# A change to a kernel

A Trainium2 kernel in Tile. Each change is traced through the code before it is run; then its result is given, and at the end why.

## The inputs

From the reference program:

~~~python
kernel_name = 'mk_decoder_postln_d1_seqx_r4_1db7b8'
~~~

The reference program's inputs, by name, type and shape:

~~~text
x: float32 [8, 512, 256]
ctx_1024: float32 [8, 512, 256]
L0_attn_Wq: float32 [256, 256]
L0_attn_Wkv: float32 [256, 512]
L0_attn_q_g: float32 [16]
L0_attn_q_b: float32 [16]
L0_attn_k_g: float32 [16]
L0_attn_k_b: float32 [16]
L0_attn_Wwin: float32 [256, 32]
L0_attn_bwin: float32 [32]
L0_attn_Wout: float32 [256, 256]
L0_ffn_router_w: float32 [8, 256]
L0_ffn_expert_w1: float32 [8, 1024, 256]
L0_ffn_expert_w2: float32 [8, 256, 1024]
~~~

## The kernel

This version passes the check below.

~~~python
from contextlib import ExitStack
import concourse.bass as bass
import concourse.tile as tile
from concourse import mybir
from concourse.masks import make_causal_mask, make_identity
from concourse._compat import with_exitstack
F32 = mybir.dt.float32
AF = mybir.ActivationFunctionType
ALU = mybir.AluOpType
AX = mybir.AxisListType
PSUM = bass.MemoryType.PSUM
P = 128
L = 512
E = 256
KC = E // P
H = 16
D = E // H
W = 17
HALO = W // 2
T = L // P
NX = 8
FF = 1024
GB = 2
GT = GB * T
NEG = -3.0e38
EPS = 1e-5
@with_exitstack
def decoder_layer_kernel(
    ctx: ExitStack,
    tc: tile.TileContext,
    x: bass.AP,
    cx: bass.AP,
    wq: bass.AP,
    wkv: bass.AP,
    wwin: bass.AP,
    wout: bass.AP,
    gain: bass.AP,
    shift: bass.AP,
    bwin: bass.AP,
    rwt: bass.AP,
    w1: bass.AP,
    w2: bass.AP,
    out: bass.AP,
):
    nc = tc.nc
    B = x.shape[0]
    groups, b = [], 0
    while b < B:
        groups.append(range(b, min(b + (GB if b else 1), B)))
        b = groups[-1].stop
    cpool = ctx.enter_context(tc.tile_pool(name="const", bufs=1))
    gpool = ctx.enter_context(tc.tile_pool(name="group", bufs=2))
    apool = ctx.enter_context(tc.tile_pool(name="attn", bufs=1))
    spool = ctx.enter_context(tc.tile_pool(name="small", bufs=2))
    wpool = ctx.enter_context(tc.tile_pool(name="weights", bufs=3))
    hpool = ctx.enter_context(tc.tile_pool(name="hidden", bufs=9))
    ps_h = ctx.enter_context(tc.tile_pool(name="ps_h", bufs=2, space=PSUM))
    ps_o = ctx.enter_context(tc.tile_pool(name="ps_o", bufs=2, space=PSUM))
    ps_m = ctx.enter_context(tc.tile_pool(name="ps_m", bufs=4, space=PSUM))
    wall = cpool.tile([P, KC, 3 * E + 2 * H], F32, name="wall")
    nc.sync.dma_start(wall[:, :, 0:E], wq.rearrange("(k p) n -> p k n", p=P))
    nc.sync.dma_start(wall[:, :, E : 3 * E], wkv.rearrange("(k p) n -> p k n", p=P))
    nc.sync.dma_start(wall[:, :, 3 * E :], wwin.rearrange("(k p) n -> p k n", p=P))
    ident = cpool.tile([P, P], F32, name="ident")
    make_identity(nc, ident)
    causal = cpool.tile([P, P], F32, name="causal")
    make_causal_mask(nc, causal, mask_val=-1.0e10)
    eps = cpool.tile([P, 1], F32, name="eps")
    nc.gpsimd.memset(eps, EPS)
    pos = cpool.tile([P, W], F32, name="pos")
    nc.gpsimd.iota(
        pos, [[1, W]], base=-HALO, channel_multiplier=0, allow_small_or_imprecise_dtypes=True
    )
    rel = cpool.tile([P, W], F32, name="rel")
    nc.scalar.activation(rel, pos, AF.Abs)
    rank = cpool.tile([P, NX], F32, name="rank")
    nc.gpsimd.iota(
        rank, [[-1, NX]], base=NX, channel_multiplier=0, allow_small_or_imprecise_dtypes=True
    )
    khalo = cpool.tile([P, T + 2 * HALO, E], F32, name="khalo")
    vhalo = cpool.tile([P, T + 2 * HALO, E], F32, name="vhalo")
    nc.vector.memset(khalo, 0.0)
    nc.gpsimd.memset(vhalo, 0.0)
    gain_sb = cpool.tile([P, 2 * E], F32, name="gain_sb")
    shift_sb = cpool.tile([P, 2 * E], F32, name="shift_sb")
    bwin_sb = cpool.tile([P, 2 * H], F32, name="bwin_sb")
    wout_sb = cpool.tile([P, KC, E], F32, name="wout_sb")
    rwt_sb = cpool.tile([P, KC, NX], F32, name="rwt_sb")
    def load_rest():
        nc.sync.dma_start(bwin_sb, bwin.to_broadcast([P, 2 * H]))
        nc.sync.dma_start(gain_sb, gain.to_broadcast([P, 2 * E]))
        nc.sync.dma_start(shift_sb, shift.to_broadcast([P, 2 * E]))
        nc.sync.dma_start(wout_sb, wout.rearrange("(k p) n -> p k n", p=P))
        nc.sync.dma_start(rwt_sb, rwt.rearrange("(k p) n -> p k n", p=P))
    def transposed(dst, src, by_token):
        for kc in range(KC):
            pt = ps_m.tile([P, L], F32, tag="m", name="pt")
            for t in range(T):
                nc.tensor.transpose(
                    pt[:, t * P : (t + 1) * P], src[:, t, kc * P : (kc + 1) * P], ident
                )
            d = dst[:, kc, :]
            if by_token == "split":
                nc.scalar.copy(
                    d.rearrange("c (t p) -> c t p", t=T), pt.rearrange("c (p t) -> c t p", t=T)
                )
            elif by_token == "merge":
                nc.scalar.copy(
                    d.rearrange("c (p t) -> c p t", t=T), pt.rearrange("c (t p) -> c p t", t=T)
                )
            else:
                nc.scalar.copy(d, pt)
            yield
    def layernorm(a):
        st = spool.tile([P, T, nc.vector.BN_STATS_DIM], F32, tag="st", name="st")
        mv = spool.tile([P, T, nc.vector.BN_AGGR_DIM], F32, tag="mv", name="mv")
        for j in range(T):
            nc.vector.bn_stats(st[:, j, :], a[:, j, :])
            nc.vector.bn_aggr(mv[:, j, :], st[:, j, :])
        rs = spool.tile([P, T], F32, tag="rs", name="rs")
        nc.scalar.activation(rs, mv[:, :, 1], AF.Sqrt, bias=eps)
        nc.vector.reciprocal(rs, rs)
        for j in range(T):
            nc.vector.tensor_scalar(
                a[:, j, :], a[:, j, :], mv[:, j, 0:1], rs[:, j : j + 1], ALU.subtract, ALU.mult
            )
    def spread(halo):
        own = halo[:, HALO : HALO + T, :]
        for by in (-2, -1, 1, 2):
            at = HALO + by * T
            n = P - abs(by)
            cuts = [(0, n)] if n % 14 == 0 else [(0, n - 1), (n - 1, n)]
            for lo, hi in cuts:
                s, d = (lo, lo - by) if by < 0 else (lo + by, lo)
                nc.sync.dma_start(
                    halo[d : d + hi - lo, at : at + T, :], own[s : s + hi - lo, :, :]
                )
    def local_attention(xb):
        xT = apool.tile([P, KC, L], F32, tag="T", name="xT", bufs=3)
        yield from transposed(xT, xb, "split")
        qk = apool.tile([P, T, 2 * E], F32, tag="qk", name="qk")
        wp = spool.tile([P, T, 2 * H], F32, tag="wp", name="wp")
        var = spool.tile([P, T, 2 * H], F32, tag="var", name="var")
        for t in range(T):
            pa = ps_m.tile([P, 2 * E], F32, tag="m", name="pa")
            pb = ps_m.tile([P, E + 2 * H], F32, tag="m", name="pb")
            for kc in range(KC):
                lhs = xT[:, kc, t * P : (t + 1) * P]
                nc.tensor.matmul(
                    pa, lhs, wall[:, kc, 0 : 2 * E], start=(kc == 0), stop=(kc == KC - 1)
                )
            for kc in range(KC):
                lhs = xT[:, kc, t * P : (t + 1) * P]
                nc.tensor.matmul(
                    pb, lhs, wall[:, kc, 2 * E :], start=(kc == 0), stop=(kc == KC - 1)
                )
            nc.scalar.activation(qk[:, t, :], pa, AF.Silu)
            nc.scalar.activation(vhalo[:, HALO + t, :], pb[:, 0:E], AF.Silu)
            nc.vector.tensor_tensor(wp[:, t, :], pb[:, E:], bwin_sb, ALU.add)
            yield
        nc.scalar.activation(wp, wp, AF.Silu)
        spread(vhalo)
        yield
        for t in range(T):
            qt = qk[:, t, :].rearrange("p (h d) -> p h d", d=D)
            mean = spool.tile([P, 2 * H], F32, tag="mean", name="mean")
            nc.vector.tensor_reduce(mean, qt, AX.X, ALU.add)
            nc.vector.scalar_tensor_tensor(
                qt, mean[:, :, None].to_broadcast([P, 2 * H, D]), -1.0 / D, qt, ALU.mult, ALU.add
            )
            sq = apool.tile([P, 2 * E], F32, tag="sq", name="sq", bufs=2)
            nc.scalar.activation(sq, qk[:, t, :], AF.Square)
            nc.vector.tensor_reduce(
                var[:, t, :], sq.rearrange("p (h d) -> p h d", d=D), AX.X, ALU.add
            )
            yield
        nc.scalar.activation(var, var, AF.Sqrt, bias=eps, scale=1.0 / D)
        nc.vector.reciprocal(var, var)
        for t in range(T):
            qt = qk[:, t, :].rearrange("p (h d) -> p h d", d=D)
            nc.vector.tensor_tensor(
                qt, qt, var[:, t, :, None].to_broadcast([P, 2 * H, D]), ALU.mult
            )
            nc.gpsimd.tensor_tensor(qk[:, t, :], qk[:, t, :], gain_sb, ALU.mult)
            nc.gpsimd.tensor_tensor(
                khalo[:, HALO + t, :], qk[:, t, E:], shift_sb[:, E:], ALU.add
            )
            nc.gpsimd.tensor_tensor(
                qk[:, t, 0:E], qk[:, t, 0:E], shift_sb[:, 0:E], ALU.add
            )
            yield
        spread(khalo)
        nc.scalar.activation(wp, wp, AF.Sigmoid)
        width = spool.tile([P, T, H], F32, tag="width", name="width")
        sharp = spool.tile([P, T, H], F32, tag="sharp", name="sharp")
        nc.vector.tensor_scalar(width, wp[:, :, 0:H], float(HALO), 0.5, ALU.mult, ALU.add)
        nc.vector.tensor_scalar(sharp, wp[:, :, H:], 9.5, 0.5, ALU.mult, ALU.add)
        pen = apool.tile([P, T * H, W], F32, tag="s", name="pen", bufs=3)
        full = [P, T * H, W]
        nc.vector.tensor_tensor(
            pen,
            rel[:, None, :].to_broadcast(full),
            width.rearrange("p t h -> p (t h)")[:, :, None].to_broadcast(full),
            ALU.subtract,
        )
        nc.vector.tensor_tensor(
            pen, pen, sharp.rearrange("p t h -> p (t h)")[:, :, None].to_broadcast(full), ALU.mult
        )
        nc.scalar.activation(pen, pen, AF.Sigmoid)
        yield
        HH = H // 2
        C = HH * D
        s = apool.tile([P, T * H, W], F32, tag="s", name="s", bufs=3)
        for t in range(T):
            for c in range(2):
                prod = apool.tile([P, W, C], F32, tag="prod", name="prod", bufs=2)
                nc.vector.tensor_tensor(
                    prod,
                    khalo[:, t : t + W, c * C : (c + 1) * C],
                    qk[:, t, None, c * C : (c + 1) * C].to_broadcast([P, W, C]),
                    ALU.mult,
                )
                nc.vector.tensor_reduce(
                    s[:, t * H + c * HH : t * H + (c + 1) * HH, :],
                    prod.rearrange("p w (h d) -> p h w d", d=D),
                    AX.X,
                    ALU.add,
                )
                yield
        nc.vector.scalar_tensor_tensor(s, pen, -4.0e4, s, ALU.mult, ALU.add)
        top = spool.tile([P, T * H], F32, tag="top", name="top")
        nc.vector.tensor_reduce(top, s, AX.X, ALU.max)
        nc.vector.tensor_tensor(s, s, top[:, :, None].to_broadcast(full), ALU.subtract)
        nc.scalar.activation(s, s, AF.Exp, scale=0.25)
        den = spool.tile([P, T * H], F32, tag="den", name="den")
        nc.vector.tensor_reduce(den, s, AX.X, ALU.add)
        nc.vector.reciprocal(den, den)
        yield
        o = apool.tile([P, T, E], F32, tag="o", name="o")
        for t in range(T):
            for c in range(2):
                prod = apool.tile([P, W, C], F32, tag="prod", name="prod", bufs=2)
                a = s[:, t * H + c * HH : t * H + (c + 1) * HH, :]
                nc.vector.tensor_tensor(
                    prod.rearrange("p w (h d) -> p w h d", d=D),
                    vhalo[:, t : t + W, c * C : (c + 1) * C].rearrange(
                        "p w (h d) -> p w h d", d=D
                    ),
                    a.rearrange("p h w -> p w h")[:, :, :, None].to_broadcast([P, W, HH, D]),
                    ALU.mult,
                )
                nc.vector.tensor_reduce(
                    o[:, t, c * C : (c + 1) * C], prod.rearrange("p w c -> p c w"), AX.X, ALU.add
                )
                yield
        oh = o.rearrange("p t (h d) -> p (t h) d", d=D)
        nc.vector.tensor_tensor(
            oh, oh, den[:, :, None].to_broadcast([P, T * H, D]), ALU.mult
        )
        oT = apool.tile([P, KC, L], F32, tag="T", name="oT", bufs=3)
        yield from transposed(oT, o, "merge")
        for jj in range(T // 2):
            py = ps_m.tile([P, 2, E], F32, tag="m", name="py")
            for j in range(2):
                for kc in range(KC):
                    at = (2 * jj + j) * P
                    nc.tensor.matmul(
                        py[:, j, :],
                        oT[:, kc, at : at + P],
                        wout_sb[:, kc, :],
                        start=(kc == 0),
                        stop=(kc == KC - 1),
                    )
            y = spool.tile([P, 2, E], F32, tag="y", name="y", bufs=1)
            nc.scalar.activation(y, py, AF.Silu)
            xj = xb[:, 2 * jj : 2 * jj + 2, :]
            nc.vector.tensor_tensor(xj, xj, y, ALU.add)
            yield
        layernorm(xb)
        yield
    def cross_attention(xb, c):
        cT = apool.tile([P, KC, L], F32, tag="T", name="cT", bufs=3)
        yield from transposed(cT, c, "keep")
        xT = apool.tile([P, KC, L], F32, tag="T", name="x1T", bufs=3)
        yield from transposed(xT, xb, "keep")
        for j in range(T):
            n = (j + 1) * P
            ps = ps_m.tile([P, L], F32, tag="m", name="ps")
            for kc in range(KC):
                nc.tensor.matmul(
                    ps[:, :n],
                    xT[:, kc, j * P : n],
                    cT[:, kc, :n],
                    start=(kc == 0),
                    stop=(kc == KC - 1),
                )
            nc.vector.tensor_tensor(ps[:, j * P : n], ps[:, j * P : n], causal, ALU.add)
            top = spool.tile([P, 1], F32, tag="xtop", name="xtop")
            nc.vector.tensor_reduce(top, ps[:, :n], AX.X, ALU.max)
            nc.vector.tensor_scalar_mul(top, top, -1.0 / 16.0)
            pr = spool.tile([P, L], F32, tag="pr", name="pr")
            den = spool.tile([P, 1], F32, tag="xden", name="xden")
            nc.scalar.activation(
                pr[:, :n], ps[:, :n], AF.Exp, bias=top, scale=1.0 / 16.0, accum_out=den
            )
            nc.vector.reciprocal(den, den)
            pt = ps_m.tile([P, L], F32, tag="m", name="pt2")
            for i in range(j + 1):
                nc.tensor.transpose(
                    pt[:, i * P : (i + 1) * P], pr[:, i * P : (i + 1) * P], ident
                )
            prT = spool.tile([P, L], F32, tag="prT", name="prT")
            nc.scalar.copy(prT[:, :n], pt[:, :n])
            yield
            po = ps_m.tile([P, E], F32, tag="m", name="po")
            for i in range(j + 1):
                nc.tensor.matmul(
                    po, prT[:, i * P : (i + 1) * P], c[:, i, :], start=(i == 0), stop=(i == j)
                )
            nc.vector.scalar_tensor_tensor(
                xb[:, j, :], po, den, xb[:, j, :], ALU.mult, ALU.add
            )
            yield
        layernorm(xb)
        yield
    def route(xT, rw):
        pr = ps_m.tile([P, T, NX], F32, tag="m", name="pscore")
        for j in range(T):
            for kc in range(KC):
                nc.tensor.matmul(
                    pr[:, j, :],
                    xT[:, kc, j * P : (j + 1) * P],
                    rwt_sb[:, kc, :],
                    start=(kc == 0),
                    stop=(kc == KC - 1),
                )
        full = [P, T, NX]
        def small(name, shape):
            return spool.tile(shape, F32, tag=name, name=name)
        sc = small("sc", full)
        nc.vector.tensor_copy(sc, pr)
        hot, top = [], []
        for n in range(2):
            m = small(f"m{n}", [P, T])
            nc.vector.tensor_reduce(m, sc, AX.X, ALU.max)
            eq = small("eq", full)
            nc.vector.tensor_tensor(eq, sc, m[:, :, None].to_broadcast(full), ALU.is_equal)
            nc.vector.tensor_tensor(eq, eq, rank[:, None, :].to_broadcast(full), ALU.mult)
            first = small("first", [P, T])
            nc.vector.tensor_reduce(first, eq, AX.X, ALU.max)
            oh = small(f"oh{n}", full)
            nc.vector.tensor_tensor(oh, eq, first[:, :, None].to_broadcast(full), ALU.is_equal)
            if n == 0:
                nc.vector.scalar_tensor_tensor(sc, oh, NEG, sc, ALU.mult, ALU.add)
            hot.append(oh)
            top.append(m)
        ex = small("ex", [P, T])
        nc.vector.tensor_tensor(ex, top[1], top[0], ALU.subtract)
        nc.scalar.activation(ex, ex, AF.Exp)
        inv = small("inv", [P, T])
        nc.vector.tensor_scalar_add(inv, ex, 1.0)
        nc.vector.reciprocal(inv, inv)
        nc.vector.tensor_tensor(ex, ex, inv, ALU.mult)
        nc.vector.tensor_tensor(rw, hot[0], inv[:, :, None].to_broadcast(full), ALU.mult)
        nc.vector.tensor_tensor(
            hot[1], hot[1], ex[:, :, None].to_broadcast(full), ALU.mult
        )
        nc.vector.tensor_tensor(rw, rw, hot[1], ALU.add)
    def attend(group, acc, x2T, rw):
        for i, b in enumerate(group):
            xb = acc[:, i * T : (i + 1) * T, :]
            nc.sync.dma_start(xb, x[b].rearrange("(j p) c -> p j c", p=P))
            if b == 0:
                load_rest()
            c = apool.tile([P, T, E], F32, tag="ctx", name="c")
            nc.sync.dma_start(c, cx[b].rearrange("(j p) c -> p j c", p=P))
            yield from local_attention(xb)
            yield from cross_attention(xb, c)
            yield from transposed(x2T[:, :, i, :], xb, "keep")
            route(x2T[:, :, i, :], rw[:, i * T : (i + 1) * T, :])
            yield
    def experts(group, acc, x2T, rw):
        NF = FF // P
        for e in range(NX):
            w1s, w2s = [], []
            for hf in range(2):
                w1h = wpool.tile([P, KC, FF // 2], F32, tag="w1", name="w1h")
                nc.sync.dma_start(w1h, w1[e, hf])
                w1s.append(w1h)
            for hf in range(2):
                w2h = wpool.tile([P, NF // 2, E], F32, tag="w2", name="w2h")
                nc.sync.dma_start(w2h, w2[e, hf])
                w2s.append(w2h)
            for i, b in enumerate(group):
                hs = []
                for fc in range(NF):
                    hf, f = divmod(fc, NF // 2)
                    ph = ps_h.tile([P, L], F32, tag="h", name="ph")
                    for kc in range(KC):
                        nc.tensor.matmul(
                            ph,
                            w1s[hf][:, kc, f * P : (f + 1) * P],
                            x2T[:, kc, i, :],
                            start=(kc == 0),
                            stop=(kc == KC - 1),
                        )
                    h = hpool.tile([P, L], F32, tag="hid", name="h")
                    nc.scalar.activation(h, ph, AF.Gelu)
                    hs.append(h)
                    yield
                for j in range(T):
                    po = ps_o.tile([P, E], F32, tag="o", name="pf")
                    for fc in range(NF):
                        hf, f = divmod(fc, NF // 2)
                        nc.tensor.matmul(
                            po,
                            hs[fc][:, j * P : (j + 1) * P],
                            w2s[hf][:, f, :],
                            start=(fc == 0),
                            stop=(fc == NF - 1),
                        )
                    k = i * T + j
                    nc.vector.scalar_tensor_tensor(
                        acc[:, k, :], po, rw[:, k, e : e + 1], acc[:, k, :], ALU.mult, ALU.add
                    )
                    yield
                if e == NX - 1:
                    a = acc[:, i * T : (i + 1) * T, :]
                    layernorm(a)
                    nc.sync.dma_start(out[b].rearrange("(j p) c -> p j c", p=P), a)
    def group_tiles():
        acc = gpool.tile([P, GT, E], F32, tag="acc", name="acc")
        x2T = gpool.tile([P, KC, GB, L], F32, tag="x2T", name="x2T")
        rw = gpool.tile([P, GT, NX], F32, tag="rw", name="rw")
        return acc, x2T, rw
    cur = group_tiles()
    steps = sum(1 for _ in attend(groups[0], *cur))
    for n, group in enumerate(groups):
        after = groups[n + 1] if n + 1 < len(groups) else ()
        nxt = group_tiles() if after else None
        ahead = attend(after, *nxt) if after else iter(())
        per_step = steps * len(after) / (0.9 * NX * len(group) * (FF // P + T))
        owed = 0.0
        for _ in experts(group, *cur):
            owed += per_step
            while owed >= 1.0:
                next(ahead, None)
                owed -= 1.0
        for _ in ahead:
            pass
        cur = nxt
def kernel(**inputs):
    import numpy as np
    import concourse.bacc as _bacc
    import concourse.tile as _tile
    from concourse import mybir as _mybir
    from concourse.bass_utils import run_bass_kernel_spmd as _run
    a = {k: np.asarray(v) for k, v in inputs.items()}
    half = FF // 2
    given = {
        "x": a["x"],
        "ctx": a["ctx_1024"],
        "wq": a["L0_attn_Wq"],
        "wkv": a["L0_attn_Wkv"],
        "wwin": a["L0_attn_Wwin"],
        "wout": a["L0_attn_Wout"],
        "gain": np.concatenate([np.tile(a["L0_attn_q_g"], H), np.tile(a["L0_attn_k_g"], H)])[None],
        "shift": np.concatenate([np.tile(a["L0_attn_q_b"], H), np.tile(a["L0_attn_k_b"], H)])[None],
        "bwin": a["L0_attn_bwin"][None],
        "rwt": a["L0_ffn_router_w"].T,
        "w1": a["L0_ffn_expert_w1"].reshape(NX, 2, half, KC, P).transpose(0, 1, 4, 3, 2),
        "w2": a["L0_ffn_expert_w2"].reshape(NX, E, 2, half // P, P).transpose(0, 2, 4, 3, 1),
    }
    nc = _bacc.Bacc("TRN2", target_bir_lowering=False, num_devices=1)
    arrays, args = {}, []
    for name, v in given.items():
        v = np.ascontiguousarray(v)
        arrays[f"in_{name}_dram"] = v
        args.append(
            nc.dram_tensor(
                f"in_{name}_dram", v.shape, _mybir.dt.from_np(v.dtype), kind="ExternalInput"
            ).ap()
        )
    args.append(
        nc.dram_tensor("out_0_dram", a["x"].shape, F32, kind="ExternalOutput").ap()
    )
    with _tile.TileContext(nc) as tc:
        decoder_layer_kernel(tc, *args)
    r = _run(nc, [arrays], core_ids=[0])
    return r.results[0]["out_0_dram"]
~~~

## The check

Each version is built for the chip and then run in the instruction-level simulator with its race detector on. The run must end, and the outputs must be finite and agree with the reference within bounds. A version can fail by a data race, a semaphore race, a deadlock, NaN or inf, wrong values, a read of memory that it has not written, or a refusal by the build. The simulator fills memory that was never written with NaN and refuses most reads of bytes that still belong to an earlier tile. Tile gives a tile its slot at its first write; tiles of one tag take their slots in the order in which the code first writes them, while other ready work may be reordered; a deadlock over slots is found when the kernel is built.

## Change 1, to the kernel above

~~~diff
--- before.py
+++ after.py
@@ -20,8 +20,10 @@
 T = L // P
 NX = 8
 FF = 1024
-GB = 2
-GT = GB * T
+TS = 256
+SJ = TS // P
+ROW = E + 1 + NX
+I32 = mybir.dt.int32
 NEG = -3.0e38
 EPS = 1e-5
 @with_exitstack
@@ -44,16 +46,17 @@
 ):
     nc = tc.nc
     B = x.shape[0]
-    groups, b = [], 0
-    while b < B:
-        groups.append(range(b, min(b + (GB if b else 1), B)))
-        b = groups[-1].stop
+    N = B * L
+    tiles_max = (2 * N + NX * (TS - 1)) // TS
+    last = N // TS
     cpool = ctx.enter_context(tc.tile_pool(name="const", bufs=1))
-    gpool = ctx.enter_context(tc.tile_pool(name="group", bufs=2))
+    xpool = ctx.enter_context(tc.tile_pool(name="rows", bufs=2))
+    ypool = ctx.enter_context(tc.tile_pool(name="sorted", bufs=2))
+    dpool = ctx.enter_context(tc.tile_pool(name="dram", bufs=1, space=bass.MemoryType.DRAM))
     apool = ctx.enter_context(tc.tile_pool(name="attn", bufs=1))
     spool = ctx.enter_context(tc.tile_pool(name="small", bufs=2))
-    wpool = ctx.enter_context(tc.tile_pool(name="weights", bufs=3))
-    hpool = ctx.enter_context(tc.tile_pool(name="hidden", bufs=9))
+    wpool = ctx.enter_context(tc.tile_pool(name="weights", bufs=4))
+    hpool = ctx.enter_context(tc.tile_pool(name="hidden", bufs=5))
     ps_h = ctx.enter_context(tc.tile_pool(name="ps_h", bufs=2, space=PSUM))
     ps_o = ctx.enter_context(tc.tile_pool(name="ps_o", bufs=2, space=PSUM))
     ps_m = ctx.enter_context(tc.tile_pool(name="ps_m", bufs=4, space=PSUM))
@@ -77,6 +80,46 @@
     nc.gpsimd.iota(
         rank, [[-1, NX]], base=NX, channel_multiplier=0, allow_small_or_imprecise_dtypes=True
     )
+    before = cpool.tile([P, P], F32, name="before")
+    nc.gpsimd.memset(before, 1.0)
+    nc.gpsimd.affine_select(
+        before, before, [[1, P]], ALU.is_gt, 0.0, base=0, channel_multiplier=-1
+    )
+    ones = cpool.tile([P, P], F32, name="ones")
+    nc.gpsimd.memset(ones, 1.0)
+    expert = cpool.tile([P, NX], F32, name="expert")
+    nc.gpsimd.iota(
+        expert, [[1, NX]], base=0, channel_multiplier=0, allow_small_or_imprecise_dtypes=True
+    )
+    region = cpool.tile([P, NX], F32, name="region")
+    nc.gpsimd.iota(
+        region, [[N, NX]], base=0, channel_multiplier=0, allow_small_or_imprecise_dtypes=True
+    )
+    number = cpool.tile([P, tiles_max], F32, name="number")
+    nc.gpsimd.iota(
+        number, [[1, tiles_max]], base=0, channel_multiplier=0,
+        allow_small_or_imprecise_dtypes=True,
+    )
+    slot = cpool.tile([P, SJ], F32, name="slot")
+    nc.gpsimd.iota(
+        slot, [[P, SJ]], base=0, channel_multiplier=1, allow_small_or_imprecise_dtypes=True
+    )
+    nowhere = cpool.tile([P, SJ], F32, name="nowhere")
+    nc.gpsimd.iota(
+        nowhere, [[P, SJ]], base=N, channel_multiplier=1, allow_small_or_imprecise_dtypes=True
+    )
+    token = cpool.tile([P, B * T], F32, name="token")
+    nc.gpsimd.iota(
+        token, [[P, B * T]], base=0, channel_multiplier=1, allow_small_or_imprecise_dtypes=True
+    )
+    zero = cpool.tile([P, NX], F32, name="zero")
+    nc.gpsimd.memset(zero, 0.0)
+    count = cpool.tile([P, NX], F32, name="count")
+    nc.vector.tensor_copy(count, region)
+    done = cpool.tile([P, NX], F32, name="done")
+    nc.vector.memset(done, 0.0)
+    sorted_x = dpool.tile([NX * N + TS, ROW], F32, name="sorted_x")
+    total = dpool.tile([N + TS, E], F32, name="total")
     khalo = cpool.tile([P, T + 2 * HALO, E], F32, name="khalo")
     vhalo = cpool.tile([P, T + 2 * HALO, E], F32, name="vhalo")
     nc.vector.memset(khalo, 0.0)
@@ -323,7 +366,10 @@
             yield
         layernorm(xb)
         yield
-    def route(xT, rw):
+    def route(xr, b):
+        xb = xr[:, :, 0:E]
+        xT = apool.tile([P, KC, L], F32, tag="T", name="x2T", bufs=3)
+        yield from transposed(xT, xb, "keep")
         pr = ps_m.tile([P, T, NX], F32, tag="m", name="pscore")
         for j in range(T):
             for kc in range(KC):
@@ -335,8 +381,8 @@
                     stop=(kc == KC - 1),
                 )
         full = [P, T, NX]
-        def small(name, shape):
-            return spool.tile(shape, F32, tag=name, name=name)
+        def small(name, shape, dtype=F32):
+            return spool.tile(shape, dtype, tag=name, name=name)
         sc = small("sc", full)
         nc.vector.tensor_copy(sc, pr)
         hot, top = [], []
@@ -354,6 +400,26 @@
                 nc.vector.scalar_tensor_tensor(sc, oh, NEG, sc, ALU.mult, ALU.add)
             hot.append(oh)
             top.append(m)
+        both = small("both", full)
+        nc.vector.tensor_tensor(both, hot[0], hot[1], ALU.add)
+        yield
+        pp = ps_m.tile([P, 2, T * NX], F32, tag="m", name="pplace")
+        bothf = both.rearrange("p t e -> p (t e)")
+        nc.tensor.matmul(pp[:, 0, :], before, bothf, start=True, stop=True)
+        nc.tensor.matmul(pp[:, 1, :], ones, bothf, start=True, stop=True)
+        place = small("place", full)
+        for j in range(T):
+            js = slice(j * NX, (j + 1) * NX)
+            nc.vector.tensor_tensor(place[:, j, :], pp[:, 0, js], count, ALU.add)
+            nc.vector.tensor_tensor(count, pp[:, 1, js], count, ALU.add)
+        to = small("to", [P, 2, T], I32)
+        for n in range(2):
+            at = small("at", full)
+            nc.vector.tensor_tensor(at, place, hot[n], ALU.mult)
+            atr = small("atr", [P, T])
+            nc.vector.tensor_reduce(atr, at, AX.X, ALU.add)
+            nc.vector.tensor_copy(to[:, n, :], atr)
+        yield
         ex = small("ex", [P, T])
         nc.vector.tensor_tensor(ex, top[1], top[0], ALU.subtract)
         nc.scalar.activation(ex, ex, AF.Exp)
@@ -361,94 +427,196 @@
         nc.vector.tensor_scalar_add(inv, ex, 1.0)
         nc.vector.reciprocal(inv, inv)
         nc.vector.tensor_tensor(ex, ex, inv, ALU.mult)
+        rw = xr[:, :, E + 1 :]
         nc.vector.tensor_tensor(rw, hot[0], inv[:, :, None].to_broadcast(full), ALU.mult)
         nc.vector.tensor_tensor(
             hot[1], hot[1], ex[:, :, None].to_broadcast(full), ALU.mult
         )
         nc.vector.tensor_tensor(rw, rw, hot[1], ALU.add)
-    def attend(group, acc, x2T, rw):
-        for i, b in enumerate(group):
-            xb = acc[:, i * T : (i + 1) * T, :]
-            nc.sync.dma_start(xb, x[b].rearrange("(j p) c -> p j c", p=P))
-            if b == 0:
-                load_rest()
-            c = apool.tile([P, T, E], F32, tag="ctx", name="c")
-            nc.sync.dma_start(c, cx[b].rearrange("(j p) c -> p j c", p=P))
-            yield from local_attention(xb)
-            yield from cross_attention(xb, c)
-            yield from transposed(x2T[:, :, i, :], xb, "keep")
-            route(x2T[:, :, i, :], rw[:, i * T : (i + 1) * T, :])
-            yield
-    def experts(group, acc, x2T, rw):
-        NF = FF // P
-        for e in range(NX):
-            w1s, w2s = [], []
-            for hf in range(2):
-                w1h = wpool.tile([P, KC, FF // 2], F32, tag="w1", name="w1h")
-                nc.sync.dma_start(w1h, w1[e, hf])
-                w1s.append(w1h)
-            for hf in range(2):
-                w2h = wpool.tile([P, NF // 2, E], F32, tag="w2", name="w2h")
-                nc.sync.dma_start(w2h, w2[e, hf])
-                w2s.append(w2h)
-            for i, b in enumerate(group):
-                hs = []
-                for fc in range(NF):
-                    hf, f = divmod(fc, NF // 2)
-                    ph = ps_h.tile([P, L], F32, tag="h", name="ph")
-                    for kc in range(KC):
-                        nc.tensor.matmul(
-                            ph,
-                            w1s[hf][:, kc, f * P : (f + 1) * P],
-                            x2T[:, kc, i, :],
-                            start=(kc == 0),
-                            stop=(kc == KC - 1),
-                        )
-                    h = hpool.tile([P, L], F32, tag="hid", name="h")
-                    nc.scalar.activation(h, ph, AF.Gelu)
-                    hs.append(h)
-                    yield
-                for j in range(T):
-                    po = ps_o.tile([P, E], F32, tag="o", name="pf")
-                    for fc in range(NF):
-                        hf, f = divmod(fc, NF // 2)
-                        nc.tensor.matmul(
-                            po,
-                            hs[fc][:, j * P : (j + 1) * P],
-                            w2s[hf][:, f, :],
-                            start=(fc == 0),
-                            stop=(fc == NF - 1),
-                        )
-                    k = i * T + j
-                    nc.vector.scalar_tensor_tensor(
-                        acc[:, k, :], po, rw[:, k, e : e + 1], acc[:, k, :], ALU.mult, ALU.add
+        nc.vector.tensor_copy(xr[:, :, E], token[:, b * T : (b + 1) * T])
+        yield
+        nc.sync.dma_start(
+            total[b * L : (b + 1) * L, :].rearrange("(j p) c -> p j c", p=P), xb
+        )
+        for j in range(T):
+            for n in range(2):
+                nc.gpsimd.indirect_dma_start(
+                    out=sorted_x[:, :],
+                    out_offset=bass.IndirectOffsetOnAxis(ap=to[:, n, j : j + 1], axis=0),
+                    in_=xr[:, j, :],
+                    in_offset=None,
+                )
+        yield
+    def plan(m, all_of_it):
+        def small(name, shape, dtype=F32):
+            return spool.tile(shape, dtype, tag="p_" + name, name=name, bufs=1)
+        have = small("have", [P, NX])
+        nc.vector.tensor_tensor(have, count, region, ALU.subtract)
+        whole_i = small("whole_i", [P, NX], I32)
+        nc.vector.tensor_scalar_add(whole_i, have, float(TS - 1) if all_of_it else 0.0)
+        nc.vector.tensor_single_scalar(
+            whole_i, whole_i, TS.bit_length() - 1, op=ALU.arith_shift_right
+        )
+        whole = small("whole", [P, NX])
+        nc.vector.tensor_copy(whole, whole_i)
+        free = small("free", [P, NX])
+        nc.vector.tensor_tensor(free, whole, done, ALU.subtract)
+        upto = small("upto", [P, NX + 1])
+        nc.vector.memset(upto[:, 0:1], 0.0)
+        nc.vector.tensor_tensor_scan(upto[:, 1:], free, zero, 0.0, ALU.add, ALU.add)
+        full = [P, m, NX]
+        mine = spool.tile(full, F32, tag="mine", name="mine", bufs=2)
+        nc.vector.tensor_tensor(
+            mine[:, :, 1:],
+            upto[:, None, 1:NX].to_broadcast([P, m, NX - 1]),
+            number[:, 0:m, None].to_broadcast([P, m, NX - 1]),
+            ALU.is_le,
+        )
+        e = small("e", [P, m])
+        nc.vector.tensor_reduce(e, mine[:, :, 1:], AX.X, ALU.add)
+        nc.vector.tensor_tensor(
+            mine,
+            expert[:, None, :].to_broadcast(full),
+            e[:, :, None].to_broadcast(full),
+            ALU.is_equal,
+        )
+        start = small("start", [P, NX])
+        nc.vector.tensor_tensor(start, whole, upto[:, 1:], ALU.subtract)
+        pick = small("pick", full)
+        nc.vector.tensor_tensor(pick, mine, start[:, None, :].to_broadcast(full), ALU.mult)
+        at = small("at", [P, m])
+        nc.vector.tensor_reduce(at, pick, AX.X, ALU.add)
+        nc.vector.tensor_tensor(at, at, number[:, 0:m], ALU.add)
+        nc.vector.tensor_scalar(at, at, float(last), float(TS), ALU.min, ALU.mult)
+        nc.vector.tensor_tensor(pick, mine, have[:, None, :].to_broadcast(full), ALU.mult)
+        taken = spool.tile([P, m], F32, tag="taken", name="taken", bufs=2)
+        nc.vector.tensor_reduce(taken, pick, AX.X, ALU.add)
+        nc.vector.tensor_tensor(taken, taken, at, ALU.subtract)
+        where = spool.tile([P, 2, m], I32, tag="where", name="where", bufs=2)
+        nc.vector.tensor_copy(where[:, 0, :], e)
+        nc.vector.scalar_tensor_tensor(
+            where[:, 1, :], e, float(N), at, ALU.mult, ALU.add
+        )
+        nc.vector.tensor_scalar_min(upto, upto, float(m))
+        nc.vector.tensor_tensor(done, done, upto[:, 1:], ALU.add)
+        nc.vector.tensor_tensor(done, done, upto[:, 0:NX], ALU.subtract)
+        return mine, taken, where
+    def attend(b):
+        xr = xpool.tile([P, T, ROW], F32, tag="xr", name="xr")
+        xb = xr[:, :, 0:E]
+        nc.sync.dma_start(xb, x[b].rearrange("(j p) c -> p j c", p=P))
+        if b == 0:
+            load_rest()
+        c = apool.tile([P, T, E], F32, tag="ctx", name="c")
+        nc.sync.dma_start(c, cx[b].rearrange("(j p) c -> p j c", p=P))
+        yield from local_attention(xb)
+        yield from cross_attention(xb, c)
+        yield from route(xr, b)
+    def load_tile(tiles, i):
+        mine, taken, where = tiles
+        e = nc.sync.value_load(where[0:1, 0, i : i + 1], min_val=0, max_val=NX - 1)
+        at = nc.sync.value_load(where[0:1, 1, i : i + 1], min_val=0, max_val=NX * N)
+        xs = ypool.tile([P, SJ, ROW], F32, tag="xs", name="xs")
+        nc.sync.dma_start(
+            xs, sorted_x[bass.ds(at, TS), :].rearrange("(j p) c -> p j c", p=P)
+        )
+        w1s, w2s = [], []
+        for hf in range(2):
+            w1h = wpool.tile([P, KC, FF // 2], F32, tag="w1", name="w1h")
+            nc.sync.dma_start(
+                w1h, w1[bass.ds(e, 1), hf].rearrange("o p k f -> p (o k) f")
+            )
+            w1s.append(w1h)
+        for hf in range(2):
+            w2h = wpool.tile([P, FF // P // 2, E], F32, tag="w2", name="w2h")
+            nc.sync.dma_start(
+                w2h, w2[bass.ds(e, 1), hf].rearrange("o p f c -> p (o f) c")
+            )
+            w2s.append(w2h)
+        to = spool.tile([P, SJ], F32, tag="sto", name="sto")
+        nc.vector.scalar_tensor_tensor(
+            to, slot, taken[:, i : i + 1], nowhere, ALU.is_ge, ALU.mult
+        )
+        nc.vector.tensor_tensor(to, to, xs[:, :, E], ALU.max)
+        toi = spool.tile([P, SJ], I32, tag="toi", name="toi")
+        nc.vector.tensor_tensor(toi, to, nowhere, ALU.min)
+        full = [P, SJ, NX]
+        gate = spool.tile(full, F32, tag="gate", name="gate")
+        nc.vector.tensor_tensor(
+            gate, xs[:, :, E + 1 :], mine[:, None, i, :].to_broadcast(full), ALU.mult
+        )
+        g = spool.tile([P, SJ], F32, tag="g", name="g")
+        nc.vector.tensor_reduce(g, gate, AX.X, ALU.add)
+        xT = ypool.tile([P, KC, TS], F32, tag="xsT", name="xsT")
+        pt = ps_o.tile([P, KC, TS], F32, tag="o", name="pxs")
+        for kc in range(KC):
+            for j in range(SJ):
+                nc.tensor.transpose(
+                    pt[:, kc, j * P : (j + 1) * P], xs[:, j, kc * P : (kc + 1) * P], ident
+                )
+        nc.vector.tensor_copy(xT, pt)
+        return xT, w1s, w2s, toi, g
+    NF = FF // P
+    def hidden(xT, w1s):
+        hs = []
+        for fp in range(NF // 2):
+            ph = ps_h.tile([P, 2, TS], F32, tag="h", name="ph")
+            for u in range(2):
+                hf, f = divmod(2 * fp + u, NF // 2)
+                for kc in range(KC):
+                    nc.tensor.matmul(
+                        ph[:, u, :],
+                        w1s[hf][:, kc, f * P : (f + 1) * P],
+                        xT[:, kc, :],
+                        start=(kc == 0),
+                        stop=(kc == KC - 1),
                     )
-                    yield
-                if e == NX - 1:
-                    a = acc[:, i * T : (i + 1) * T, :]
-                    layernorm(a)
-                    nc.sync.dma_start(out[b].rearrange("(j p) c -> p j c", p=P), a)
-    def group_tiles():
-        acc = gpool.tile([P, GT, E], F32, tag="acc", name="acc")
-        x2T = gpool.tile([P, KC, GB, L], F32, tag="x2T", name="x2T")
-        rw = gpool.tile([P, GT, NX], F32, tag="rw", name="rw")
-        return acc, x2T, rw
-    cur = group_tiles()
-    steps = sum(1 for _ in attend(groups[0], *cur))
-    for n, group in enumerate(groups):
-        after = groups[n + 1] if n + 1 < len(groups) else ()
-        nxt = group_tiles() if after else None
-        ahead = attend(after, *nxt) if after else iter(())
-        per_step = steps * len(after) / (0.9 * NX * len(group) * (FF // P + T))
-        owed = 0.0
-        for _ in experts(group, *cur):
-            owed += per_step
-            while owed >= 1.0:
-                next(ahead, None)
-                owed -= 1.0
-        for _ in ahead:
+            h = hpool.tile([P, 2, TS], F32, tag="hid", name="h")
+            nc.scalar.activation(h, ph, AF.Gelu)
+            hs.append(h)
+            yield hs
+    def back(hs, w2s, toi, g):
+        for j in range(SJ):
+            po = ps_o.tile([P, E], F32, tag="o", name="pf")
+            for fc in range(NF):
+                hf, f = divmod(fc, NF // 2)
+                nc.tensor.matmul(
+                    po,
+                    hs[fc // 2][:, fc % 2, j * P : (j + 1) * P],
+                    w2s[hf][:, f, :],
+                    start=(fc == 0),
+                    stop=(fc == NF - 1),
+                )
+            y = spool.tile([P, E], F32, tag="ye", name="ye", bufs=3)
+            nc.vector.tensor_scalar_mul(y, po, g[:, j : j + 1])
+            nc.gpsimd.indirect_dma_start(
+                out=total[:, :],
+                out_offset=bass.IndirectOffsetOnAxis(ap=toi[:, j : j + 1], axis=0),
+                in_=y,
+                in_offset=None,
+                compute_op=ALU.add,
+            )
+            yield
+    for b in range(B):
+        for _ in attend(b):
             pass
+    m = tiles_max
+    tiles = plan(m, True)
+    ctx.enter_context(tc.manual_schedule(engines={mybir.EngineType.SP}))
+    nxt = load_tile(tiles, 0)
+    for i in range(m):
         cur = nxt
+        for hs in hidden(cur[0], cur[1]):
+            pass
+        if i + 1 < m:
+            nxt = load_tile(tiles, i + 1)
+        for _ in back(hs, *cur[2:]):
+            pass
+    for b in range(B):
+        a = xpool.tile([P, T, E], F32, tag="xr", name="a")
+        nc.sync.dma_start(a, total[b * L : (b + 1) * L, :].rearrange("(j p) c -> p j c", p=P))
+        layernorm(a)
+        nc.sync.dma_start(out[b].rearrange("(j p) c -> p j c", p=P), a)
 def kernel(**inputs):
     import numpy as np
     import concourse.bacc as _bacc
~~~

### Trace

1. The hunks in order.
 - Constants: `GB` and `GT` go. `TS=256`, `SJ=2`, `ROW=265` and `I32` come in.
 - Setup and pools: groups give way to `N`, `tiles_max`, `last`. The new pools are `rows`, `sorted` and a DRAM pool. `weights` has 4 buffers and `hidden` has 5.
 - Constant tiles: `before`, `ones`, `expert`, `region`, `number`, `slot`, `nowhere`, `token`, `zero`, `count`, `done`. The DRAM tiles are `sorted_x [8N+256, 265]` and `total [N+256, 256]`.
 - `route`: it makes its own transpose, a PSUM tile `pplace`, row positions `to`, a copy of x into `total`, and eight indirect scatters into `sorted_x`.
 - `plan`: expert, start row and valid count per 256-row tile.
 - `attend`, `load_tile`, `hidden`, `back`: one batch per call, then register-addressed loads, the expert MLP and an accumulating scatter into `total`.
 - Driver: all attention, then `plan`, then the tiles under manual SP order, then the final layernorm.

2. Space. Bytes per partition, approximate:
 - Constants come to about 57,000, of which the two halos are 40,960 and `wall` 6,400.
 - `xr` is 2×4,240 = 8,480. `xs` and `xsT` are 2×2,120 + 2×2,048 = 8,336.
 - The attention pool is 12,288+8,192+4,096+13,056+17,408+4,096+4,096 = 63,232.
 - Weights are 8×4,096 = 32,768. Hidden is 5×2,048 = 10,240. The small pool is about 26,000.
 The sum is near 206,000 against about 212,800. The removed `acc` and `x2T` alone held 32,768. PSUM stays at 2+2+4 banks, and `pxs`, `ph` and `pplace` each fit 2 KiB. This closes.

3. Does `pplace` break accumulation? `pp[:, 0, :]` and `pp[:, 1, :]` share a bank, and both matmuls use start=True. The second clears the has_written bits, not the data, as the Trainium skill's PSUM page states. The first group is one matmul and is already complete, so its values stay. Each vector read takes one PSUM input, `pp`, plus SBUF `count`.

4. Are the positions right? `affine_select` keeps 1 where column − partition > 0, so `before[k, m]=1` for k<m. `before.T @ both` therefore counts earlier partitions. For j=0, `place` is prefix + `count`, and `count` starts at e·N. `count` then grows by the column total from `ones`. The product with `hot[n]` leaves one term. With N a few thousand, 8N is far below 2^24, so the fp32 values are exact. Regions cannot overlap, since one expert gets at most N tokens. This closes.

5. Are the scatters ordered? Each `indirect_dma_start` writes `sorted_x[:, :]`, and Tile tracks the whole tile, so a later load of `sorted_x[bass.ds(at, TS), :]` waits. Row positions within one DMA are distinct. All `ROW` columns of `xr` are written before the scatter: 0:E by x and its updates, E by `token`, and E+1: by `rw`.

6. `plan` by hand, taking N=2048 as an example: `tiles_max=(4096+2040)//256=23`, `last=8`. With counts 500, 520, … `whole=(have+255)>>8` gives 2, 3, …. `upto[1]=2` and `upto[2]=5`.
 - Tile 0: e=0, start=2−2=0, at=0, taken=500.
 - Tile 1: at=256, taken=244.
 - Tile 2: e=1, start=3−5=−2, at=(−2+2)·256=0.
 - A tile past `upto[8]`: e=7, at between the padded count and 8·256=N, taken ≤ 0.
 The largest row is 7N+N=8N, and 8N+256 is the tile's end. The `value_load` maximum is `NX * N`. Bounds close. `mine[:, :, 0]` is written by the `is_equal` pass before any full read.

7. Slots and SP order. SP issues `load_tile(0)`, then `load_tile(1)` before `back(0)`. Weights have four slots per tag and two are used per tile, so tile 1 fits. Tile 2's loads wait for `hidden(0)` and `back(0)`, written earlier, and neither needs a later SP instruction. `hidden` uses 4 of 5 slots, and the fifth allocation comes after `back` of the earlier tile is in the program. The final loop loads then stores in order with two `xr` slots. No cycle appears.

8. The accumulating scatter. `total` rows 0..N−1 are written by `nc.sync.dma_start(total[b * L ...` before any accumulate. The Trainium skill's DMA page warns against duplicate indices and unordered accumulates. Within a tile the tokens are distinct and the spare rows are `nowhere` = N+slot. Between DMAs the tracked `total` orders them.

9. Who writes the rows that a partial tile reads? In tile 1 of step 6, `xs` loads rows 256..511 of the region, while scatters wrote only 0..499. Rows 500..511 of `sorted_x` have no writer: no memset or DMA fills the tile. The bound `tiles_max` also leaves surplus tiles unless every remainder is nearly worst. Each surplus tile reads rows above expert 7's count, wholly unwritten. Since 2N assignments over eight experts rarely all fill multiples of 256, such reads are close to certain on every schedule.

10. Is that harmless by masking? Those bytes are NaN in the simulator.
 - Index: `to` is `nowhere` for invalid slots, then `nc.vector.tensor_tensor(to, to, xs[:, :, E], ALU.max)` meets NaN, then `ALU.min` with `nowhere`. If max and min return the number, the index is a spare row. If they pass NaN, the int32 index need not be a spare row. The Trainium skill does not say which.
 - Gate: `xs[:, :, E + 1 :] * mine` gives NaN even where `mine` is 0, so `g` is NaN for those slots.
 - Data: the transposed NaN rows enter `xT`, then `h`, `po` and `y`. A token column affects only its own output row, so valid rows stay clean.

11. The spare rows `total[N:N+TS]` also have no initial writer, yet `compute_op=ALU.add` reads its destination before writing. That is NaN plus NaN. The last loop reads only `total[b * L : (b + 1) * L, :]`, so the output itself can stay finite if the indices hold. On the way, however, vector, PE and activation instructions all consume NaN.

12. Weighing. Positions, bounds, slots, PSUM groups and DMA order close. What remains is the load of unwritten `sorted_x` rows, met at the first partial tile. Its symptom is non-finite data in `xs`, `to`, `gate` and `xT`. A check of values on the way stops there. The same fault could be reported as a read of unwritten memory. A pass would need the simulator to tolerate NaN in intermediates and max/min to drop it. The forecast is NaN on the way.

Verdict before the run: it produces NaN or inf (chance of passing: 27 in 100).

### Result

The version produced NaN or inf.

~~~text
NonfiniteError: sorted_x_132 has 56180 nan elements, 82.8125%
~~~

## Trying a fix

Step 9 found it: one `xs` load covers `TS` × `ROW` = 67840 elements of `sorted_x`, and 56180 NaN is 212 whole rows, 82.8125%, leaving 44 written. `sorted_x` needs finite rows before its scatters; step 11's spare rows of `total` can be given them before the accumulates.

~~~diff
--- before.py
+++ after.py
@@ -121,4 +121,15 @@
     sorted_x = dpool.tile([NX * N + TS, ROW], F32, name="sorted_x")
     total = dpool.tile([N + TS, E], F32, name="total")
+    blank = xpool.tile([P, T, ROW], F32, tag="xr", name="blank")
+    nc.vector.memset(blank, 0.0)
+    for lo in range(0, NX * N + TS, L):
+        hi = min(lo + L, NX * N + TS)
+        nc.sync.dma_start(
+            sorted_x[lo:hi, :].rearrange("(j p) c -> p j c", p=P),
+            blank[:, 0 : (hi - lo) // P, :],
+        )
+    nc.sync.dma_start(
+        total[N : N + TS, :].rearrange("(j p) c -> p j c", p=P), blank[:, 0:SJ, 0:E]
+    )
     khalo = cpool.tile([P, T + 2 * HALO, E], F32, name="khalo")
     vhalo = cpool.tile([P, T + 2 * HALO, E], F32, name="vhalo")
~~~

The zero fill covers all 8N+256 rows, in 512-row pieces and a 256-row tail, and Tile orders the scatters after it. Blank slots then get index `nowhere`, gate 0 and a finite product. `blank` borrows an `xr` slot, so space does not grow and the slot frees once the fills end. The remaining risk is a second fault in the accumulating scatters, which the early stop would have hidden; a pass is more likely. Chance of passing: 80 in 100.

The patched version passed the check.

The pass confirms that no load now reads unwritten `sorted_x` rows, and the patched version was not run on a chip. The patch cures the fault. `blank` holds one of the two `xr` slots, so the first write of a later `xr` tile waits for the fills. A tile in `cpool` would avoid that for about 4,240 bytes per partition. The `total` hunk was not tested alone.

## Why change 1 failed

The deciding rule comes from the check: memory that was never written is NaN, DRAM scratch included, and the load of a whole block reads its padding rows too. `taken` masks slots only after that load. Before the change nothing was packed by count: `experts` read `x2T[:, :, i, :]`, which `transposed` had filled for all `L` tokens, and added into `acc`, which the load of `x[b]` had filled.

The spare rows of `total` had no initial writer either, and an accumulating DMA reads its destination. No run reported them.

Harm on a chip is unclear. Finite leftovers end in spare rows of `total` that the last loop does not read. NaN leftovers meet `ALU.max` and `ALU.min` on an index, and a transpose that the Trainium skill's TensorE page gives as `in.T @ identity`; how either treats NaN was not tested.

The trace in hindsight. The verdict was right, and step 9 decided it. The space, bounds and slot arguments of steps 2, 6 and 7 hold. Step 12 places the symptom in "`xs`, `to`, `gate` and `xT`"; the message names `sorted_x`, the source of the load, before any of those is used.

Step 10 rested on a guess with "valid rows stay clean". The Trainium skill's TensorE page gives the transpose as `in.T @ identity`, and whether NaN in one row reaches others was not tested. The result leaves that open, and the max/min doubt too.

Step 11's unwritten `total[N:]` rows are filled from `blank` in the patched version. No run shows whether they alone would have failed the check.

To carry over. When a change packs rows by count into a DRAM scratch tile and reads it back in fixed-size blocks, check that something writes the padding rows before the load. Masks applied after the load do not protect it, and the destination rows of an accumulating DMA need the same check.
